# A change to a kernel

A Trainium2 kernel in raw Bass. Each change is traced through the code before it is run; then its result is given, and at the end why.

## The inputs

From the reference program:

~~~python
kernel_name = 'mk_seq_preln_d4_jaxref_r8_87b3b8'
~~~

The reference program's inputs, by name, type and shape:

~~~text
L0_attn_x: float32 [1, 2048, 128]
L0_attn_Wq: float32 [128, 128]
L0_attn_bq: float32 [128]
L0_attn_Wk: float32 [128, 128]
L0_attn_bk: float32 [128]
L0_attn_Wv: float32 [128, 128]
L0_attn_bv: float32 [128]
L0_attn_Wo: float32 [128, 128]
L0_attn_bo: float32 [128]
L0_ffn_W1: float32 [512, 128]
L0_ffn_W2: float32 [128, 512]
L0_ffn_ln_g: float32 [128]
L0_ffn_ln_b: float32 [128]
L0_ffn_router_W: float32 [64, 128]
L0_ffn_router_b: float32 [64]
L0_ffn_raw_U: float32 [64, 128]
L0_ffn_raw_V: float32 [64, 128]
L0_ffn_gamma: float32 [1, 1, 128]
L1_attn_Wq: float32 [128, 128]
L1_attn_bq: float32 [128]
L1_attn_Wk: float32 [128, 128]
L1_attn_bk: float32 [128]
L1_attn_Wv: float32 [128, 128]
L1_attn_bv: float32 [128]
L1_attn_Wo: float32 [128, 128]
L1_attn_bo: float32 [128]
L1_ffn_w1: float32 [128, 512]
L1_ffn_b1: float32 [512]
L1_ffn_w2: float32 [512, 128]
L1_ffn_b2: float32 [128]
L2_attn_Wq: float32 [128, 1024]
L2_attn_Wk: float32 [128, 256]
L2_attn_Wv: float32 [128, 256]
L2_attn_Wo: float32 [1024, 128]
L2_ffn_gate_w: float32 [128, 8]
L2_ffn_w1: float32 [8, 128, 512]
L2_ffn_b1: float32 [8, 512]
L2_ffn_w2: float32 [8, 512, 128]
L2_ffn_b2: float32 [8, 128]
L2_ffn_gamma: float32 [128]
L2_ffn_beta: float32 [128]
L3_attn_w_att_val: float32 [16, 8, 8]
L3_attn_wv_w: float32 [128, 128]
L3_attn_wv_b: float32 [128]
L3_attn_out_w: float32 [128, 128]
L3_attn_out_b: float32 [128]
L3_ffn_norm_scale: float32 [128]
L3_ffn_gate_w: float32 [128, 8]
L3_ffn_gate_b: float32 [8]
L3_ffn_mlp1_w: float32 [8, 128, 512]
L3_ffn_mlp1_b: float32 [8, 512]
L3_ffn_mlp2_w: float32 [8, 256, 128]
L3_ffn_mlp2_b: float32 [8, 128]
~~~

## The kernel

This version passes the check below. Parts that the changes do not touch are left out, as marked.

~~~python
from contextlib import ExitStack
import numpy as np
import concourse.bass as bass
from concourse import mybir
ALU = mybir.AluOpType
ACT = mybir.ActivationFunctionType
AX = mybir.AxisListType
F32 = mybir.dt.float32
BF16 = mybir.dt.bfloat16
F16 = mybir.dt.float16
P = 128
S = 2048
H = 16
CW = 512
CH = S // CW
# ... lines 16 to 21 left out
ONE_PAIR = float(np.array([0x3F803F80], np.uint32).view(np.float32)[0])
# ... lines 23 to 27 left out
    def sem(n):
        taken.append(nc.alloc_semaphore(f"{name}_{n}"))
        return taken[-1]
# ... lines 31 to 35 left out
class Shape:
    def __init__(self, wide, scale, ident, group, blocks, dtype, v_cols, v_dims, order, max_row0, max_scale,
                 max_banks, out_bank0, out_banks, o_rows, q_loads, k_loads):
        self.wide = wide
        self.scale = scale
        self.ident = ident
        self.group = group
        self.groups = H // group
# ... lines 44 to 56 left out
def attention_core(nc, psum, cfg, q_ring, k_res, xn, w_v, v_width, v_all, load_k, load_q, store_o, name):
    with ExitStack() as ctx:
        def sb(n, shape, dt):
            return ctx.enter_context(nc.sbuf_tensor(f"{name}_{n}", shape, dt))
        sem = stage_semaphores(nc, ctx, name)
# ... lines 62 to 77 left out
        k_loaded = [sem(f"k_loaded{g}") for g in range(cfg.groups)]
# ... lines 79 to 105 left out
        PER = P // cfg.v_cols
# ... lines 107 to 115 left out
        def _(pe):
# ... lines 117 to 146 left out
            def pv(h, kt, first):
# ... lines 148 to 151 left out
                for c in range(first, first + PER):
                    at = cfg.v_cols * (c % PER)
                    mm = nc.tensor.matmul(psum[at:at + cfg.v_cols, cfg.out_bank0 + c // PER, :], v_head[:, kt, :],
# ... lines 155 to 157 left out
            def sum_up(h, last=False):
                pe.wait_ge(dve_added, (h + 1) * (2 * (TT - 1)))
                pe.wait_ge(pool_added, (h + 1) * (2 * (TT - 1)))
                pe.wait_ge(max_copied, H if last else h + 2)
# ... lines 162 to 165 left out
            def head(h, ahead, first=False):
# ... lines 167 to 204 left out
            for g in range(1, cfg.groups):
# ... lines 206 to 210 left out
            head(0, 2, first=True)
            with pe.Fori(1, H - 2) as h:
                head(h, 2)
            head(H - 2, 1)
            head(H - 1, 0)
            for first in range(0, CH, PER):
                pv(H - 1, TT - 1, first)
            if cfg.wide:
                sum_up(H - 1, last=True)
        @block.scalar
        def _(act):
            for t in range(TT):
                act.wait_ge(v_ready, t + 1)
                nc.scalar.copy(v_all[:, t, :], psum[:, V_BANKS[t % 2], 0:v_width]).then_inc(v_copied, 1)
            def head(h):
                for kt in range(TT):
                    for c in range(CH):
# ... lines 228 to 234 left out
                        nc.scalar.activation(probs[:, CH * (kt % 2) + c, :], psum[:, c, :], ACT.Exp,
                                             scale=cfg.scale).then_inc(exp_done, 1)
            head(0)
            with act.Fori(1, H) as h:
                head(h)
# ... lines 240 to 249 left out
        def _(dve):
# ... lines 251 to 276 left out
            def head(h, ahead, first=False):
# ... lines 278 to 303 left out
            head(0, 2, first=True)
            with dve.Fori(1, H - 2) as h:
                head(h, 2)
            head(H - 2, 1)
            head(H - 1, 0)
            if cfg.wide:
                for c in range(2):
                    add_up(dve, nc.vector, H - 1, TT - 1, c, dve_added)
            copy_out(H - 1)
            if cfg.wide:
                copy_sum(H - 1)
        @block.gpsimd
        def _(pool):
# ... lines 317 to 329 left out
            def split_max(hm):
# ... lines 331 to 333 left out
                nc.gpsimd.tensor_tensor(max_parts[:, 0, :], max_row[:, :], scale_row[:, :],
                                        ALU.mult).then_inc(split_step, 1)
                nc.gpsimd.tensor_tensor(max_rest[:, :], max_row[:, :], scale_row[:, :],
                                        ALU.mult).then_inc(split_step, 1)
                pool.wait_ge(split_step, k + 2)
                nc.gpsimd.tensor_tensor(max_rest2[:, :], max_rest[:, :], max_parts[:, 0, :],
                                        ALU.subtract).then_inc(split_step, 1)
                pool.wait_ge(split_step, k + 3)
                nc.gpsimd.tensor_tensor(max_parts[:, 1, :], max_rest[:, :], max_parts[:, 0, :],
                                        ALU.subtract).then_inc(split_step, 1)
                pool.wait_ge(split_step, k + 4)
                nc.gpsimd.tensor_tensor(max_parts[:, 2, :], max_rest2[:, :], max_parts[:, 1, :],
                                        ALU.subtract).then_inc(split_step, 1)
# ... lines 347 to 350 left out
            def head(h, ahead):
# ... lines 352 to 360 left out
            head(0, 1)
            with pool.Fori(1, H - 1) as h:
                head(h, 1)
            head(H - 1, 0)
        @block.sync
        def _(sp):
            def put_max_rows(hm):
                sp.wait_ge(split_step, (hm + 1) * 5)
                for j in range(3):
                    dst = q_ring[cfg.max_row0 + j:cfg.max_row0 + j + 1,
                                 bass.ds((hm % 4) * (cfg.blocks * S) + (cfg.blocks - 1) * S, S)]
                    sp.dma_start(dst, max_parts[:, j, :]).then_inc(max_rows_in, 16)
# ... lines 373 to 388 left out
            for g in range(2, cfg.groups):
# ... lines 390 to 394 left out
            with sp.Fori(1, H - 3) as h:
# ... lines 396 to 398 left out
            for h in range(H - 3, H - 1):
                put_out(h - 1)
                put_max_rows(h + 1)
            put_out(H - 2)
            put_out(H - 1)
            sp.wait_ge(out_stored, H * 16 * CH)
            if cfg.wide:
                sp.wait_ge(sum_stored, H * 16)
def attend(nc, psum, ident, xn, w_v, v_width, v_all, q_ring, k_res, q_dram, k_dram, o_dram, wide, scale, name):
    if wide:
        order = [("max", 0), ("score", 0), ("score", 1), ("max", 1), ("score", 2), ("score", 3), ("max", 2),
                 ("pv", 0), ("max", 3), ("pv", 2)]
        cfg = Shape(wide=True, scale=scale, ident=ident, group=4, blocks=2, dtype=F16, v_cols=64, v_dims=64,
                    order=order, max_row0=64, max_scale=1.0 / MAX_UNIT, max_banks=(4, 7, 4, 7), out_bank0=5,
                    out_banks=2, o_rows=64, q_loads=3, k_loads=3)
        def load_q(sp, h, loaded):
            at = (h % 4) * (2 * S)
            rows = bass.ds(h * 64, 64)
            sp.dma_start(q_ring[:, bass.ds(at, S)], q_dram[:, rows, :]).then_inc(loaded, 16)
            sp.dma_start(q_ring[0:64, bass.ds(at + S, S)], q_dram[0:1, rows, :]).then_inc(loaded, 16)
            sp.dma_start(q_ring[64:67, bass.ds(at + S, S)], q_ring[96:99, bass.ds(at + S, S)]).then_inc(loaded, 16)
        def load_k(sp, g, loaded):
            at = g * 2 * S
            rows = slice(g * 64, g * 64 + 64)
            sp.dma_start(k_res[0:64, at:at + S], k_dram[0, rows, :]).then_inc(loaded, 16)
            sp.dma_start(k_res[64:128, at:at + S], k_dram[0, rows, :]).then_inc(loaded, 16)
            sp.dma_start(k_res[0:64, at + S:at + 2 * S], k_dram[1, rows, :]).then_inc(loaded, 16)
        def store_o(sp, h, c, src):
            if c is None:
                return sp.dma_start(o_dram[bass.ds(h, 1), 64, :], src)
            return sp.dma_start(o_dram[bass.ds(h, 1), 0:64, c * CW:(c + 1) * CW], src)
    else:
        order = [("max", 0), ("score", 0), ("score", 1), ("max", 1), ("score", 2), ("score", 3), ("max", 2),
                 ("max", 3), ("pv", 0)]
        cfg = Shape(wide=False, scale=scale, ident=ident, group=1, blocks=1, dtype=BF16, v_cols=32, v_dims=8,
                    order=order, max_row0=48, max_scale=1.0, max_banks=(4, 5, 4, 7), out_bank0=6,
                    out_banks=1, o_rows=9, q_loads=4, k_loads=3)
        def load_q(sp, h, loaded):
            at = (h % 4) * S
            rows = bass.ds(h * 8, 8)
            for part, n, r in ((0, 3, 0), (1, 2, 24), (2, 1, 40)):
                sp.dma_start(q_ring[r:r + 8 * n, bass.ds(at, S)],
                             q_dram[part:part + 1, rows, :].broadcast_to([n, 8, S])).then_inc(loaded, 16)
            sp.dma_start(q_ring[48:51, bass.ds(at, S)], q_ring[64:67, bass.ds(at, S)]).then_inc(loaded, 16)
        def load_k(sp, h, loaded):
            rows = slice(h * 8, h * 8 + 8)
            for n, r in ((3, 0), (2, 24), (1, 40)):
                sp.dma_start(k_res[r:r + 8 * n, h * S:(h + 1) * S],
                             k_dram[0:n, rows, :]).then_inc(loaded, 16)
        def store_o(sp, h, c, src):
            return sp.dma_start(o_dram[bass.ds(h, 1), :, c * CW:(c + 1) * CW], src)
    attention_core(nc, psum, cfg, q_ring, k_res, xn, w_v, v_width, v_all, load_k, load_q, store_o, name)
def normalise(nc, psum, name, src, dst, mean_w, pick, eps, centre=True, gain=None, shift=None):
    with ExitStack() as ctx:
        def sb(n, shape, dt=F32):
            return ctx.enter_context(nc.sbuf_tensor(f"{name}_{n}", shape, dt))
        sem = stage_semaphores(nc, ctx, name)
        centred = sb("centred", [P, S]) if centre else src
        squares = sb("squares", [P, S])
        spread = sb("spread", [P, CW])
        scale = sb("scale", [P, CW])
        eps_col = sb("eps_col", [P, 1])
        affine = sb("affine", [P, 2])
        affine_in = sem("affine_in")
        eps_set = sem("eps_set")
        mean_ready = sem("mean_ready")
        centred_ready = sem("centred_ready")
        squares_ready = sem("squares_ready")
        var_ready = sem("var_ready")
        spread_ready = sem("spread_ready")
        scale_ready = sem("scale_ready")
# ... lines 470 to 475 stand in the diff
        @block.sync
        def _(sp):
            if gain is not None:
                sp.dma_start(affine[:, 0:1], gain).then_inc(affine_in, 16)
                if shift is not None:
                    sp.dma_start(affine[:, 1:2], shift).then_inc(affine_in, 16)
        @block.tensor
        def _(pe):
            if centre:
                for c in range(CH):
                    nc.tensor.matmul(psum[:, c, :], mean_w[:, :], part(src, c), start=True,
                                     stop=True).then_inc(mean_ready, 1)
            for c in range(CH):
# ... lines 489 to 500 stand in the diff
                if centre:
                    act.wait_ge(centred_ready, c + 1)
                nc.scalar.activation(part(squares, c), part(centred, c), ACT.Square).then_inc(squares_ready, 1)
            act.wait_ge(eps_set, 1)
            act.wait_ge(var_ready, CH)
            nc.scalar.activation(spread[:, :], psum[:, VAR_BANK, :], ACT.Sqrt,
                                 bias=eps_col[:, :]).then_inc(spread_ready, 1)
        @block.vector
        def _(dve):
            nc.vector.memset(eps_col[:, :], eps).then_inc(eps_set, 1)
            if centre:
                for c in range(CH):
                    dve.wait_ge(mean_ready, c + 1)
# ... lines 514 to 535 stand in the diff
    q_half = q_ring.shape[1] // 2
    engine.memset(q_ring[:, n * q_half:(n + 1) * q_half].bitcast(F32), 0.0).then_inc(done, 1)
    eng.wait_ge(done, 1)
    if wide:
        for i, at in enumerate(range(n * half + S, (n + 1) * half, 2 * S)):
            engine.memset(k_res[64:P, at:at + S], MAX_UNIT).then_inc(done, 1)
            eng.wait_ge(done, i + 2)
    else:
        engine.memset(k_res[:, n * half:(n + 1) * half].bitcast(F32), ONE_PAIR).then_inc(done, 1)
def project(nc, psum, name, xn, jobs, w_loads, rope, w_v, w_v_dram, rings=None, mean_w=None, exp_scale=None,
            q_jobs=0):
    J = len(jobs)
    narrow = exp_scale is None
    R = 5 if J % 5 == 0 else 4
    n_parts = 3 if narrow else 2
    LOW_LAG = 2
    with ExitStack() as ctx:
        def sb(n, shape, dt=F32):
            return ctx.enter_context(nc.sbuf_tensor(f"{name}_{n}", shape, dt))
        sem = stage_semaphores(nc, ctx, name)
        w = sb("w", [P, J, P])
        b = sb("b", [P, J])
        w_in = sem("w_in")
        if rope is not None:
            w_turned = sb("w_turned", [P, J, P])
            b_turned = sb("b_turned", [P, J])
            cos = sb("cos", [P, S])
            sin = sb("sin", [P, S])
            by_cos = sb("by_cos", [P, R, CW])
            by_sin = sb("by_sin", [P, R, CW])
        value = sb("value", [P, R, CW])
        if narrow:
            rest = sb("rest", [P, R, CW])
        else:
            squares = sb("squares", [P, J, P])
            bound = sb("bound", [P, 2])
            power = sb("power", [P, 2])
            inverse = sb("inverse", [P, 2])
            unit = sb("unit", [P, 2])
            factor = sb("factor", [P, 2])
            both = sb("both", [P, 1])
# ... lines 577 to 580 left out
        parts = sb("parts", [P, R, n_parts, CW], BF16 if narrow else F16)
# ... lines 582 to 585 left out
        rest_ready = sem("rest_ready")
# ... lines 587 to 619 left out
        if rope is not None:
            loads += [(w_turned[:, first:first + n, :], turned) for first, n, src, turned in w_loads]
        if narrow:
            loads += [(b[:, j:j + 1], jobs[j][0]) for j in range(J)]
            if rope is not None:
                loads += [(b_turned[:, j:j + 1], jobs[j][1]) for j in range(J)]
        @block.sync
        def _(sp):
            for dst, src in loads:
                sp.dma_start(dst, src).then_inc(w_in, 16)
            if rope is not None:
# ... lines 631 to 634 left out
            def store(c, n):
                sp.wait_ge(low_ready, count(c, n + 1))
                sp.dma_start(jobs[n % J][2][:, :, bass.ds(c * CW, CW)].rearrange("n p w -> p n w"),
                             parts[:, slot(c, n), :, :]).then_inc(stored[slot(c, n)], 16)
# ... lines 639 to 642 left out
        def _(pe):
            pe.wait_ge(w_in, 16 * len(loads))
# ... lines 645 to 652 left out
            def matmul(c, n):
                after(pe, turned_done if rope is not None else value_ready, count(c, n - 1))
                x_c = xn[:, bass.ds(c * CW, CW)]
                mm = nc.tensor.matmul(psum[:, n % 2, :], w[:, n, :], x_c, start=True, stop=True)
                if rope is not None:
                    mm = nc.tensor.matmul(psum[:, 2 + n % 2, :], w_turned[:, n, :], x_c, start=True, stop=True)
                mm.then_inc(proj_ready, 1)
            over_values(pe, [(matmul, 0)])
        @block.scalar
        def _(act):
            act.wait_ge(w_in, 16 * len(loads))
            if not narrow:
                nc.scalar.activation(squares[:, :, :], w[:, :, :], ACT.Square).then_inc(squares_ready, 1)
                act.wait_ge(step, 2)
                nc.scalar.activation(bound[:, :], bound[:, :], ACT.Sqrt, scale=2.0 * P * P).then_inc(root_ready, 1)
# ... lines 668 to 672 left out
            def high(c, n):
                act.wait_ge(value_ready, count(c, n + 1))
                after(act, stored[slot(c, n)], turns(c, n) * 16)
                nc.scalar.copy(parts[:, slot(c, n), 0, :], value[:, slot(c, n), :]).then_inc(high_ready, 1)
            def mid(c, n):
                act.wait_ge(rest_ready, count(c, n + 1))
                nc.scalar.copy(parts[:, slot(c, n), 1, :], rest[:, slot(c, n), :]).then_inc(mid_ready, 1)
            over_values(act, ([(biased, 0)] if rope is None else []) + [(high, 0)] + ([(mid, 1)] if narrow else []))
        @block.vector
        def _(dve):
            if rings is not None:
                preset(dve, nc.vector, *rings, not narrow, 0, dve_set)
            if not narrow:
# ... lines 686 to 695 left out
                link(nc.vector.tensor_scalar(inverse[:, :], bound[:, :], 1e-15, None, ALU.max))
                link(nc.vector.reciprocal(power[:, :], inverse[:, :]))
                link(nc.vector.tensor_scalar(unit[:, :].bitcast(mybir.dt.uint32), power[:, :].bitcast(mybir.dt.uint32),
                                             0x7F800000, None, ALU.bitwise_and))
                link(nc.vector.tensor_scalar(factor[:, :], unit[:, :], QK_BOUND, None, ALU.mult))
                link(nc.vector.tensor_tensor(both[:, :], factor[:, 0:1], factor[:, 1:2], ALU.mult))
                link(nc.vector.reciprocal(exp_scale[:, :], both[:, :]))
                link(nc.vector.tensor_scalar(exp_scale[:, :], exp_scale[:, :], 0.125, None, ALU.mult))
                for t in (w, w_turned):
                    for k, at in ((0, slice(0, q_jobs)), (1, slice(q_jobs, J))):
                        nc.vector.tensor_scalar(t[:, at, :], t[:, at, :], factor[:, k:k + 1], None,
                                                ALU.mult).then_inc(weights_ready, 1)
            dve.wait_ge(w_in, 16 * len(loads))
            if rope is not None:
                dve.wait_ge(tables_in, 32)
            def turn(c, n):
                dve.wait_ge(proj_ready, count(c, n + 1))
                after(dve, value_ready, count(c, n - R + 1))
                at = bass.ds(c * CW, CW)
                for dst, bank, bias, table in ((by_cos, n % 2, b, cos), (by_sin, 2 + n % 2, b_turned, sin)):
                    if narrow:
                        ins = nc.vector.scalar_tensor_tensor(dst[:, slot(c, n), :], psum[:, bank, :],
                                                             bias[:, n:n + 1], table[:, at], ALU.add, ALU.mult)
                    else:
                        ins = nc.vector.tensor_tensor(dst[:, slot(c, n), :], psum[:, bank, :], table[:, at], ALU.mult)
                ins.then_inc(turned_done, 1)
            def low(c, n):
                k = slot(c, n)
                if narrow:
                    dve.wait_ge(mid_ready, count(c, n + 1))
                    nc.vector.tensor_tensor(parts[:, k, 2, :], rest[:, k, :], parts[:, k, 1, :],
                                            ALU.subtract).then_inc(low_ready, 1)
                else:
                    dve.wait_ge(high_ready, count(c, n + 1))
                    nc.vector.tensor_tensor(parts[:, k, 1, :], value[:, k, :], parts[:, k, 0, :],
                                            ALU.subtract).then_inc(low_ready, 1)
            over_values(dve, [(turn, 0), (low, LOW_LAG)] if rope is not None else [(low, 0)])
        @block.gpsimd
        def _(pool):
            if rings is not None:
                preset(pool, nc.gpsimd, *rings, not narrow, 1, pool_set)
            def add(c, n):
                pool.wait_ge(turned_done, count(c, n + 1))
                after(pool, low_ready, count(c, n - R + 1))
                nc.gpsimd.tensor_tensor(value[:, slot(c, n), :], by_cos[:, slot(c, n), :], by_sin[:, slot(c, n), :],
                                        ALU.add).then_inc(value_ready, 1)
            def subtract(c, n):
                pool.wait_ge(high_ready, count(c, n + 1))
                nc.gpsimd.tensor_tensor(rest[:, slot(c, n), :], value[:, slot(c, n), :], parts[:, slot(c, n), 0, :],
                                        ALU.subtract).then_inc(rest_ready, 1)
            steps = [(add, 0)] if rope is not None else []
            if narrow:
                steps.append((subtract, 1))
            over_values(pool, steps)
def project_out(nc, psum, name, o_dram, d, w_dram, b_dram, b_v_dram, spread_dram, x):
    groups = H * d // P
    per = P // d
    SPLIT = P // H
    with ExitStack() as ctx:
        def sb(n, shape, dt=F32):
            return ctx.enter_context(nc.sbuf_tensor(f"{name}_{n}", shape, dt))
        sem = stage_semaphores(nc, ctx, name)
        w = sb("w", [P, groups, P])
# ... lines 759 to 768 stand in the diff
        consts_in = sem("consts_in")
        w_in = sem("w_in")
        o_in = [sem(f"o_in{g}") for g in range(groups)]
# ... lines 772 to 777 stand in the diff
        bias_ready = sem("bias_ready")
        b_ready = sem("b_ready")
        x_ready = sem("x_ready")
        n_loads = 1 if b_dram is None else 3
        block = ctx.enter_context(nc.Block())
        @block.sync
        def _(sp):
            sp.dma_start(sums[:, :], o_dram[:, d, :].rearrange("h (a t) -> h a t", a=SPLIT)).then_inc(sums_in, 16)
            sp.dma_start(w[:, :, :], w_dram).then_inc(consts_in, 16)
# ... lines 787 to 793 stand in the diff
        def _(pool):
# ... lines 795 to 812 stand in the diff
                after(pe, o_ready, n - 1)
                nc.tensor.matmul(psum[:, n % 2, :], spread[:, g * P:(g + 1) * P],
                                 inverse_row[:, c * CW:(c + 1) * CW], start=True, stop=True).then_inc(spread_ready, 1)
            def out(n):
                c, g = units[n]
                pe.wait_ge(o_ready, n + 1)
                nc.tensor.matmul(psum[:, CH + c, :], w[:, g, :], o_unit[:, n % 2, :],
                                 start=g == 0, stop=g == groups - 1).then_inc(y_part, 1)
            spread_sums(0)
            for n in range(len(units)):
                if n + 1 < len(units):
                    spread_sums(n + 1)
                out(n)
        @block.vector
# ... lines 827 to 832 stand in the diff
                dve.wait_ge(bias_ready, 1)
                dve.wait_ge(consts_in, 16 * n_loads)
                nc.vector.tensor_tensor(b_all[:, :], psum[:, 3, 0:1], b[:, :], ALU.add).then_inc(b_ready, 1)
            n = 0
            for c in range(CH):
                for g in range(groups):
                    dve.wait_ge(o_in[g], 16)
                    dve.wait_ge(spread_ready, n + 1)
                    after(dve, y_part, n - 1)
                    nc.vector.tensor_tensor(o_unit[:, n % 2, :], o[:, g, c * CW:(c + 1) * CW], psum[:, n % 2, :],
                                            ALU.mult).then_inc(o_ready, 1)
                    n += 1
            dve.wait_ge(b_ready, 1)
            for c in range(CH):
                dve.wait_ge(y_part, groups * (c + 1))
                at = slice(c * CW, (c + 1) * CW)
                nc.vector.scalar_tensor_tensor(x[:, at], psum[:, CH + c, :], b_all[:, 0:1], x[:, at],
                                               ALU.add, ALU.add).then_inc(x_ready, 1)
def mlp(nc, psum, name, xn, w1_dram, b1_dram, w2_dram, b2_dram, x):
    HB = 4
    with ExitStack() as ctx:
        def sb(n, shape, dt=F32):
            return ctx.enter_context(nc.sbuf_tensor(f"{name}_{n}", shape, dt))
        sem = stage_semaphores(nc, ctx, name)
        w1 = sb("w1", [P, HB * P])
        w2 = sb("w2", [P, HB, P])
        b1 = sb("b1", [P, HB])
        b2 = sb("b2", [P, 1])
        hidden = sb("hidden", [P, HB, CW])
        w_in = sem("w_in")
        b_clear = sem("b_clear")
        h_ready = sem("h_ready")
        h_done = sem("h_done")
        y_ready = sem("y_ready")
        y_part = sem("y_part")
        x_ready = sem("x_ready")
        loads = [(w1[:, :], w1_dram), (w2[:, :, :], w2_dram)]
        if b1_dram is not None:
# ... lines 871 to 873 left out
        def _(sp):
            for dst, src in loads:
                sp.dma_start(dst, src).then_inc(w_in, 16)
        @block.tensor
        def _(pe):
            pe.wait_ge(w_in, 16 * len(loads))
# ... lines 880 to 893 left out
        def _(act):
            act.wait_ge(w_in, 16 * len(loads))
            if b1_dram is None:
# ... lines 897 to 906 left out
        def _(dve):
            dve.wait_ge(w_in, 16 * len(loads))
            if b1_dram is None:
# ... lines 910 to 912 left out
            for c in range(CH):
                dve.wait_ge(y_part, HB * (c + 1))
                at = slice(c * CW, (c + 1) * CW)
                nc.vector.scalar_tensor_tensor(x[:, at], psum[:, CH + c, :], b2[:, 0:1], x[:, at],
                                               ALU.add, ALU.add).then_inc(x_ready, 1)
def route(nc, psum, name, t, w_dram, b_dram, E, gates_t, ident, kind):
    with ExitStack() as ctx:
        def sb(n, shape, dt=F32):
            return ctx.enter_context(nc.sbuf_tensor(f"{name}_{n}", shape, dt))
        sem = stage_semaphores(nc, ctx, name)
# ... lines 923 to 936 left out
        w_in = sem("w_in")
# ... lines 938 to 946 left out
        n_loads = 1 + (b_dram is not None)
        block = ctx.enter_context(nc.Block())
        @block.sync
        def _(sp):
            sp.dma_start(w[:, :], w_dram).then_inc(w_in, 16)
            if b_dram is not None:
                sp.dma_start(b[:, :], b_dram.partition_broadcast(P)).then_inc(w_in, 16)
# ... lines 954 to 958 left out
        def _(pe):
            pe.wait_ge(w_in, 16 * n_loads)
# ... lines 961 to 969 left out
        def _(dve):
# ... lines 971 to 975 left out
            dve.wait_ge(w_in, 16 * n_loads)
            for i in range(TT):
                dve.wait_ge(logit_ready, i + 1)
                if b_dram is None:
# ... lines 980 to 985 left out
            if kind == "latent":
                link(nc.vector.tensor_scalar(t1[:, :, :], logits[:, :, :], 10.0, -10.0, ALU.min, ALU.max))
                link(nc.vector.tensor_scalar(t2[:, :, :], t1[:, :, :], -1.0, None, ALU.mult))
# ... lines 989 to 993 left out
                link(nc.vector.reciprocal(gates[:, :, :], logits[:, :, :]))
                link(nc.vector.tensor_tensor(logits[:, :, :], t2[:, :, :], gates[:, :, :], ALU.mult))
                dve.wait_ge(act_out, 2)
                link(nc.vector.tensor_tensor(t2[:, :, :], logits[:, :, :], t3[:, :, :], ALU.mult))
# ... lines 998 to 1006 left out
                link(nc.vector.tensor_tensor(t2[:, :, :], t1[:, :, :], t3[:, :, :], ALU.mult))
# ... lines 1008 to 1010 left out
                link(nc.vector.reciprocal(col3[:, :], col2[:, :]))
                dve.wait_ge(act_out, 3)
                link(nc.vector.tensor_tensor(col2[:, :], col3[:, :], index_f[:, :, 0], ALU.mult))
                nc.vector.tensor_tensor(gates[:, :, :], t2[:, :, :],
                                        col2[:, :].unsqueeze(2).broadcast_to(full), ALU.mult).then_inc(gates_ready, 1)
            else:
                link(nc.vector.tensor_reduce(col[:, :], logits[:, :, :], AX.X, ALU.max))
                nc.vector.tensor_tensor(t1[:, :, :], logits[:, :, :], col[:, :].unsqueeze(2).broadcast_to(full),
                                        ALU.subtract).then_inc(act_in, 1)
                dve.wait_ge(act_out, 1)
                chosen = logits
                if kind == "probs":
                    link(nc.vector.tensor_reduce(col2[:, :], t2[:, :, :], AX.X, ALU.add))
                    link(nc.vector.reciprocal(col3[:, :], col2[:, :]))
                    link(nc.vector.tensor_tensor(t3[:, :, :], t2[:, :, :],
                                                 col3[:, :].unsqueeze(2).broadcast_to(full), ALU.mult))
# ... lines 1027 to 1041 left out
                link(nc.vector.tensor_tensor(t1[:, :, :], logits[:, :, :], t2[:, :, :], ALU.mult))
                link(nc.vector.tensor_reduce(col2[:, :], t1[:, :, :], AX.X, ALU.add))
                link(nc.vector.reciprocal(col3[:, :], col2[:, :]))
                nc.vector.tensor_tensor(gates[:, :, :], t1[:, :, :],
                                        col3[:, :].unsqueeze(2).broadcast_to(full), ALU.mult).then_inc(gates_ready, 1)
# ... lines 1047 to 1061 left out
def latent(nc, psum, name, xn, u_t_dram, u_dram, v_dram, gamma_dram, gates_t, x):
    E = 64
    with ExitStack() as ctx:
        def sb(n, shape, dt=F32):
            return ctx.enter_context(nc.sbuf_tensor(f"{name}_{n}", shape, dt))
        sem = stage_semaphores(nc, ctx, name)
# ... lines 1068 to 1072 left out
        inverse = sb("inverse", [E, 2])
        both = sb("both", [E, 1])
        gamma = sb("gamma", [P, 1])
        mixed = sb("mixed", [E, CH, CW])
        w_in = sem("w_in")
# ... lines 1078 to 1086 left out
        def _(sp):
            for dst, src in ((u_t[:, :], u_t_dram), (uv[:, 0, :], u_dram), (uv[:, 1, :], v_dram),
                             (gamma[:, :], gamma_dram)):
                sp.dma_start(dst, src).then_inc(w_in, 16)
        @block.tensor
        def _(pe):
            pe.wait_ge(w_in, 64)
# ... lines 1094 to 1105 left out
        def _(dve):
# ... lines 1107 to 1111 left out
            dve.wait_ge(w_in, 64)
            link(nc.vector.tensor_tensor(squares[:, :, :], uv[:, :, :], uv[:, :, :], ALU.mult))
# ... lines 1114 to 1116 left out
            link(nc.vector.reciprocal(inverse[:, :], length[:, :]))
            link(nc.vector.tensor_tensor(both[:, :], inverse[:, 0:1], inverse[:, 1:2], ALU.mult))
            for c in range(CH):
                dve.wait_ge(h_ready, c + 1)
                nc.vector.scalar_tensor_tensor(mixed[:, c, :], psum[0:E, c, :], both[:, 0:1],
                                               gates_t[0:E, c * CW:(c + 1) * CW], ALU.mult,
                                               ALU.mult).then_inc(mixed_ready, 1)
            for c in range(CH):
                dve.wait_ge(y_ready, c + 1)
                at = slice(c * CW, (c + 1) * CW)
                nc.vector.scalar_tensor_tensor(x[:, at], psum[:, CH + c, :], gamma[:, 0:1], x[:, at],
                                               ALU.mult, ALU.add).then_inc(x_ready, 1)
def experts(nc, psum, name, t, residual, gates_t, gates_dram, w1_dram, b1_dram, w2_dram, b2_dram, x, kind):
    E, HB = 8, 4
    OB = 4 if kind == "gelu" else 2
    with ExitStack() as ctx:
        def sb(n, shape, dt=F32):
            return ctx.enter_context(nc.sbuf_tensor(f"{name}_{n}", shape, dt))
        sem = stage_semaphores(nc, ctx, name)
# ... lines 1136 to 1148 left out
        w_in = [sem(f"w_in{e}") for e in range(E)]
# ... lines 1150 to 1175 left out
        def _(sp):
# ... lines 1177 to 1179 left out
            for e in range(E):
                sp.dma_start(w1[:, e, :], w1_dram[:, e, :]).then_inc(w_in[e], 16)
                sp.dma_start(w2[:, e, :, :], w2_dram[:, e, :, :]).then_inc(w_in[e], 16)
# ... lines 1183 to 1190 left out
        def _(pe):
# ... lines 1192 to 1198 left out
            def chunk(c):
# ... lines 1200 to 1203 left out
                for e in range(E):
                    pe.wait_ge(w_in[e], 32)
# ... lines 1206 to 1220 left out
        def _(act):
            act.wait_ge(b_in, 32)
            def gate_half(c, k):
                act.wait_ge(glu_ready, c * NY + (k + 1))
                after(act, h_done, c * NY + (k - 3))
                nc.scalar.activation(sig[:, k % 4, :], glu[:, k % 4, :], ACT.Sigmoid,
                                     scale=1.702).then_inc(sig_ready, 1)
            def chunk(c):
                for e in range(E):
# ... lines 1230 to 1236 left out
                    else:
                        for j in range(2):
# ... lines 1239 to 1241 left out
                            for i, dst in ((0, glu), (1, lin)):
                                b = e * HB + 2 * i + j
                                act.wait_ge(h_ready, c * NH + (2 * k + i + 1))
                                nc.scalar.activation(dst[:, k % 4, :], psum[:, (2 * k + i) % 4, :], ACT.Identity,
# ... lines 1246 to 1252 left out
        def _(dve):
            dve.wait_ge(b_in, 32)
            def take(c, e):
# ... lines 1256 to 1258 left out
                nc.vector.tensor_tensor(gated[:, e % 2, :], psum[:, 4 + e % 2, :], gate[:, e, :],
                                        ALU.mult).then_inc(y_taken, 1)
            def chunk(c):
                at = bass.ds(c * CW, CW)
                dve.wait_ge(bias_ready, c + 1)
                after(dve, total_step, c * E)
                nc.vector.tensor_tensor(extra[:, :], psum[:, 6, :], residual[:, at],
                                        ALU.add).then_inc(extra_ready, 1)
                for e in range(E):
                    if kind == "swiglu":
                        for j in range(2):
# ... lines 1270 to 1279 left out
                            nc.vector.scalar_tensor_tensor(prod[:, k % 4, :], lin[:, k % 4, :], 1.0,
                                                           glu[:, k % 4, :], ALU.add, ALU.mult
# ... lines 1282 to 1288 left out
        def _(pool):
# ... lines 1290 to 1300 left out
            def chunk(c):
                for e in range(E):
                    if kind == "swiglu":
                        for j in range(2):
# ... lines 1305 to 1308 left out
                            nc.gpsimd.tensor_tensor(hidden[:, k % 4, :], prod[:, k % 4, :], sig[:, k % 4, :],
                                                    ALU.mult).then_inc(h_done, 1)
# ... lines 1311 to 1314 left out
                at = bass.ds(c * CW, CW)
                pool.wait_ge(total_step, (c + 1) * E)
                nc.gpsimd.tensor_tensor(x[:, at], x[:, at], total[:, :], ALU.add).then_inc(x_ready, 1)
            over_chunks(pool, chunk)
def block_stack(nc, a, out):
    with ExitStack() as ctx:
        psum = ctx.enter_context(nc.psum_tensor("psum", [P, 8, CW], F32))
# ... lines 1322 to 1325 left out
        pick = ctx.enter_context(nc.sbuf_tensor("pick", [P, CH * P], F32))
# ... lines 1327 to 1331 left out
        def narrow_attention(n, jobs, w_loads, rope, q_ring, k_res, q_dram, k_dram, rings=None):
            o_dram = dram(f"o{n}", (H, 9, S))
            with nc.sbuf_tensor(f"v_all{n}", [P, TT, P], F32) as v_all, \
                    nc.sbuf_tensor(f"w_v{n}", [P, P], F32) as w_v:
# ... lines 1336 to 1338 left out
            project_out(nc, psum, f"out{n}", o_dram, 8, a[f"l{n}_wo"], a[f"l{n}_bo"], a[f"l{n}_bv"],
                        a["spread_narrow"], x)
        with nc.sbuf_tensor("q_ring", [P, 4 * S], BF16) as q_ring, nc.sbuf_tensor("k_res", [P, H * S], BF16) as k_res:
            with nc.Block() as block:
                @block.sync
                def _(sp):
                    for c in range(CH):
                        at = slice(c * CW, (c + 1) * CW)
                        sp.dma_start(x[:, at], a["x_t"][:, at]).then_inc(loaded, 16)
                    sp.dma_start(ident[:, :], a["identity"]).then_inc(loaded, 16)
                    sp.dma_start(pick[:, :], a["pick"]).then_inc(loaded, 16)
# ... lines 1350 to 1357 left out
            normalise(nc, psum, "norm0a", x, xn, mean_w, pick, 1e-5)
# ... lines 1359 to 1361 left out
            normalise(nc, psum, "norm0f", x, xn, mean_w, pick, 1e-5)
            with nc.sbuf_tensor("gates0", [64, S], F32) as gates_t:
                with nc.sbuf_tensor("router_in0", [P, S], F32) as router_in:
                    normalise(nc, psum, "norm0r", xn, router_in, mean_w, pick, 1e-5, gain=a["l0_ln_g"],
# ... lines 1366 to 1370 left out
            normalise(nc, psum, "norm1a", x, xn, mean_w, pick, 1e-5)
# ... lines 1372 to 1375 left out
            normalise(nc, psum, "norm1f", x, xn, mean_w, pick, 1e-5)
            mlp(nc, psum, "mlp1", xn, a["l1_w1"], a["l1_b1"], a["l1_w2"], a["l1_b2"], x)
        normalise(nc, psum, "norm2a", x, xn, mean_w, pick, 1e-5)
        q, k, o = dram("q2", (2, 8 * P, S), F16), dram("k2", (2, 2 * P, S), F16), dram("o2", (H, 65, S))
# ... lines 1380 to 1382 left out
        with nc.sbuf_tensor("v_all2", [P, TT, 2 * P], F32) as v_all, \
                nc.sbuf_tensor("w_v2", [P, 2 * P], F32) as w_v, nc.sbuf_tensor("exp_scale", [P, 1], F32) as exp_scale, \
                nc.sbuf_tensor("q_ring2", [P, 4 * 2 * S], F16) as q_ring, \
                nc.sbuf_tensor("k_res2", [P, 4 * 2 * S], F16) as k_res:
# ... lines 1387 to 1389 left out
        project_out(nc, psum, "out2", o, 64, a["l2_wo"], None, None, a["spread_wide"], x)
        normalise(nc, psum, "norm2f", x, xn, mean_w, pick, 1e-5)
        with nc.sbuf_tensor("gates2", [8, S], F32) as gates_t, nc.sbuf_tensor("expert_in2", [P, S], F32) as t:
            normalise(nc, psum, "norm2e", xn, t, mean_w, pick, 1e-5, gain=a["l2_gamma"], shift=a["l2_beta"])
            route(nc, psum, "route2", t, a["l2_gate"], None, 8, gates_t, ident, "probs")
            experts(nc, psum, "moe2", t, xn, gates_t, dram("gates2_dram", (8, S)), a["l2_w1"], a["l2_b1"], a["l2_w2"],
                    a["l2_b2"], x, "gelu")
        with nc.sbuf_tensor("q_ring3", [P, 4 * S], BF16) as q_ring, nc.sbuf_tensor("k_res3", [P, H * S], BF16) as k_res:
            normalise(nc, psum, "norm3a", x, xn, mean_w, pick, 1e-5)
            q, k = dram("q3", (3, P, S), BF16), dram("k3", (3, P, S), BF16)
            narrow_attention(3, [(a["zero_col"], None, q), (a["zero_col"], None, k)],
                             [(0, 1, a["l3_wq"], None), (1, 1, a["identity"], None)], None, q_ring, k_res, q, k,
                             (q_ring, k_res))
        normalise(nc, psum, "norm3f", x, xn, mean_w, pick, 1e-5)
        with nc.sbuf_tensor("gates3", [8, S], F32) as gates_t, nc.sbuf_tensor("expert_in3", [P, S], F32) as t:
            normalise(nc, psum, "norm3e", xn, t, mean_w, pick, 1e-5, centre=False, gain=a["l3_norm"])
            route(nc, psum, "route3", t, a["l3_gate"], a["l3_gate_b"], 8, gates_t, ident, "logits")
            experts(nc, psum, "moe3", t, xn, gates_t, dram("gates3_dram", (8, S)), a["l3_w1"], a["l3_b1"], a["l3_w2"],
                    a["l3_b2"], x, "swiglu")
        stored = ctx.enter_context(nc.semaphore("stored"))
        with nc.Block() as block:
            @block.sync
            def _(sp):
                sp.dma_start(out, x[:, :]).then_inc(stored, 16)
                sp.wait_ge(stored, 16)
def rope_tables(dim, rows, turn):
    inv = (1.0 / 10000.0 ** (np.arange(0, dim, 2, dtype=np.float32) / np.float32(dim))).astype(np.float32)
    angle = np.outer(inv, np.arange(S, dtype=np.float32)).astype(np.float32)
    d = np.arange(rows) % dim
    sign = np.where(turn(d), np.float32(-1), np.float32(1))[:, None]
    angle = angle[d % (dim // 2)]
    return np.cos(angle).astype(np.float32), (np.sin(angle) * sign).astype(np.float32)
def layout(i):
    def rows(w):
        return np.ascontiguousarray(w)
    def col(b):
        return rows(np.reshape(b, (P, 1)))
    a = {"x_t": rows(i["L0_attn_x"][0].T), "identity": np.eye(P, dtype=np.float32),
# ... lines 1428 to 1435 stand in the diff
            a[f"l{n}_b{s}"] = col(i[f"L{n}_attn_b{s}"])
    a["l0_w1"] = rows(i["L0_ffn_W1"].T)
    a["l0_w2"] = rows(i["L0_ffn_W2"].T.reshape(4, P, P).transpose(1, 0, 2))
    a["l0_ln_g"], a["l0_ln_b"] = col(i["L0_ffn_ln_g"]), col(i["L0_ffn_ln_b"])
    a["l0_router"], a["l0_router_b"] = rows(i["L0_ffn_router_W"].T), i["L0_ffn_router_b"]
    a["l0_u_t"], a["l0_u"], a["l0_v"] = rows(i["L0_ffn_raw_U"].T), i["L0_ffn_raw_U"], i["L0_ffn_raw_V"]
    a["l0_gamma"] = col(i["L0_ffn_gamma"])
    pair = np.arange(P) ^ 1
    for s in "qk":
        a[f"l1_w{s}_turned"] = rows(i[f"L1_attn_W{s}"][pair].T)
        a[f"l1_b{s}_turned"] = col(i[f"L1_attn_b{s}"][pair])
    a["l1_cos"], a["l1_sin"] = rope_tables(8, P, lambda d: d % 2 == 0)
    a["l1_w1"] = i["L1_ffn_w1"]
    a["l1_b1"] = rows(i["L1_ffn_b1"].reshape(4, P).T)
    a["l1_w2"] = rows(i["L1_ffn_w2"].reshape(4, P, P).transpose(1, 0, 2))
    a["l1_b2"] = col(i["L1_ffn_b2"])
    for s in "qkv":
        a[f"l2_w{s}"] = i[f"L2_attn_W{s}"]
    for s, n in (("q", 1024), ("k", 256)):
        a[f"l2_w{s}_turned"] = rows(i[f"L2_attn_W{s}"][:, np.arange(n) ^ 32])
    a["l2_cos"], a["l2_sin"] = rope_tables(64, P, lambda d: d < 32)
    a["l2_wo"] = rows(i["L2_attn_Wo"].reshape(8, P, P).transpose(1, 0, 2))
    a["l2_gamma"], a["l2_beta"], a["l2_gate"] = col(i["L2_ffn_gamma"]), col(i["L2_ffn_beta"]), i["L2_ffn_gate_w"]
    a["l2_w1"] = rows(i["L2_ffn_w1"].transpose(1, 0, 2))
    a["l2_b1"] = rows(i["L2_ffn_b1"].reshape(8, 4, P).transpose(2, 0, 1).reshape(P, 32))
    a["l2_w2"] = rows(i["L2_ffn_w2"].reshape(8, 4, P, P).transpose(2, 0, 1, 3))
    a["l2_b2"] = i["L2_ffn_b2"]
    wq = np.zeros((P, P), np.float32)
    for n in range(H):
        wq[8 * n:8 * n + 8, 8 * n:8 * n + 8] = i["L3_attn_w_att_val"][n]
    a["l3_wq"] = wq
    a["l3_wv"], a["l3_bv"] = rows(i["L3_attn_wv_w"].T), col(i["L3_attn_wv_b"])
    a["l3_wo"], a["l3_bo"] = rows(i["L3_attn_out_w"].T), col(i["L3_attn_out_b"])
    a["l3_norm"], a["l3_gate"], a["l3_gate_b"] = col(i["L3_ffn_norm_scale"]), i["L3_ffn_gate_w"], i["L3_ffn_gate_b"]
    halves = np.concatenate([np.arange(0, 512, 2), np.arange(1, 512, 2)])
    a["l3_w1"] = rows(i["L3_ffn_mlp1_w"][:, :, halves].transpose(1, 0, 2))
# ... lines 1472 to 1475 left out
def kernel(**inputs):
# ... lines 1477 to 1480 left out
    for name, value in layout({k: np.asarray(v) for k, v in inputs.items()}).items():
        value = np.ascontiguousarray(value)
# ... lines 1483 to 1488 left out
    return np.ascontiguousarray(r.results[0]["out_y_t"].T)[None]
~~~

## The check

Each version is built for the chip and then run in the instruction-level simulator with its race detector on. The run must end, and the outputs must be finite and agree with the reference within bounds. A version can fail by a data race, a semaphore race, a deadlock, NaN or inf, wrong values, a read of memory that it has not written, or a refusal by the build. The simulator fills memory that was never written with NaN and refuses most reads of bytes that still belong to an earlier tile. The race detector takes semaphore waits and drains, with what follows from them, as order. Queue order serves between TensorE's matmuls and transposes, except in the row-tile case below; on another engine it does not order a compute instruction's write after an earlier compute instruction's read, whatever the distance. It also counts as data races, when nothing orders them, two engines on one PSUM bank and 32-partition quadrant, reads included; two matmuls from different row tiles of one tiling mode into one bank and quadrant; and two Pool instructions in which different Q7 cores both read or both write the same 16 partitions, the cores being counted from each operand's start partition. A wait on an engine's compute instruction covers its earlier compute instructions. Most reads of SBUF or PSUM bytes last written under another tensor's name are refused, padding included.

## Change 1, to the kernel above

~~~diff
--- before.py
+++ after.py
@@ -470,6 +470,8 @@
         picked = sem("picked")
         unit_ready = sem("unit_ready")
         VAR_BANK = CH
+        def half(k):
+            return slice(k * CW // 2, (k + 1) * CW // 2)
         block = ctx.enter_context(nc.Block())
         def part(t, c):
             return t[:, c * CW:(c + 1) * CW]
@@ -489,12 +491,13 @@
                 pe.wait_ge(squares_ready, c + 1)
                 nc.tensor.matmul(psum[32 * c:32 * c + 32, VAR_BANK, :], mean_w[:, 0:32], part(squares, c),
                                  start=True, stop=True).then_inc(var_ready, 1)
-            pe.wait_ge(scale_ready, 1)
-            for c in range(CH):
-                if centre:
-                    pe.wait_ge(centred_ready, c + 1)
-                nc.tensor.matmul(psum[:, c, :], pick[:, c * P:(c + 1) * P], scale[:, :], start=True,
-                                 stop=True).then_inc(picked, 1)
+            if centre:
+                pe.wait_ge(centred_ready, CH)
+            for k in range(2):
+                pe.wait_ge(scale_ready, k + 1)
+                for c in range(CH):
+                    nc.tensor.matmul(psum[:, c, half(k)], pick[:, c * P:(c + 1) * P], scale[:, half(k)],
+                                     start=True, stop=True).then_inc(picked, 1)
         @block.scalar
         def _(act):
             for c in range(CH):
@@ -514,22 +517,26 @@
                     nc.vector.tensor_tensor(part(centred, c), part(src, c), psum[:, c, :],
                                             ALU.subtract).then_inc(centred_ready, 1)
             dve.wait_ge(spread_ready, 1)
-            nc.vector.reciprocal(scale[:, :], spread[:, :]).then_inc(scale_ready, 1)
+            for k in range(2):
+                nc.vector.reciprocal(scale[:, half(k)], spread[:, half(k)]).then_inc(scale_ready, 1)
             if gain is not None:
                 dve.wait_ge(affine_in, 16 if shift is None else 32)
             if centre:
                 dve.wait_ge(centred_ready, CH)
-            for c in range(CH):
-                dve.wait_ge(picked, c + 1)
-                if gain is None:
-                    nc.vector.tensor_tensor(part(dst, c), part(centred, c), psum[:, c, :],
-                                            ALU.mult).then_inc(unit_ready, 1)
-                else:
-                    nc.vector.scalar_tensor_tensor(part(dst, c), part(centred, c), affine[:, 0:1], psum[:, c, :],
-                                                   ALU.mult, ALU.mult).then_inc(unit_ready, 1)
+            for k in range(2):
+                for c in range(CH):
+                    at = slice(c * CW + half(k).start, c * CW + half(k).stop)
+                    dve.wait_ge(picked, k * CH + (c + 1))
+                    if gain is None:
+                        nc.vector.tensor_tensor(dst[:, at], centred[:, at], psum[:, c, half(k)],
+                                                ALU.mult).then_inc(unit_ready, 1)
+                    else:
+                        nc.vector.scalar_tensor_tensor(dst[:, at], centred[:, at], affine[:, 0:1],
+                                                       psum[:, c, half(k)], ALU.mult, ALU.mult
+                                                       ).then_inc(unit_ready, 1)
             if shift is not None:
                 for c in range(CH):
-                    dve.wait_ge(unit_ready, c + 1)
+                    dve.wait_ge(unit_ready, CH + c + 1)
                     nc.vector.tensor_scalar(part(dst, c), part(dst, c), affine[:, 1:2], None, ALU.add)
 def preset(eng, engine, q_ring, k_res, wide, n, done):
     half = k_res.shape[1] // 2
@@ -759,10 +766,13 @@
         b = sb("b", [P, 1])
         b_v = sb("b_v", [P, 1])
         b_all = sb("b_all", [P, 1])
-        spread = sb("spread", [P, groups * P])
+        spread_f = sb("spread_f", [P, groups * P])
+        spread = sb("spread", [P, groups * P], BF16)
         sums = sb("sums", [P, S // SPLIT])
         inverse = sb("inverse", [P, S // SPLIT])
-        inverse_row = sb("inverse_row", [P, S])
+        rest = sb("rest", [P, 2, S // SPLIT])
+        parts = sb("parts", [P, 3, S // SPLIT], BF16)
+        inverse_row = sb("inverse_row", [P, S], BF16)
         o = sb("o", [P, groups, S])
         o_unit = sb("o_unit", [P, 2, CW])
         sums_in = sem("sums_in")
@@ -772,6 +782,9 @@
         rows_clear = sem("rows_clear")
         inverse_ready = sem("inverse_ready")
         inverse_in = sem("inverse_in")
+        part_ready = sem("part_ready")
+        rest_ready = sem("rest_ready")
+        spread_set = sem("spread_set")
         spread_ready = sem("spread_ready")
         o_ready = sem("o_ready")
         y_part = sem("y_part")
@@ -787,7 +800,7 @@
             if b_dram is not None:
                 sp.dma_start(b[:, :], b_dram).then_inc(consts_in, 16)
                 sp.dma_start(b_v[:, :], b_v_dram).then_inc(consts_in, 16)
-            sp.dma_start(spread[:, :], spread_dram).then_inc(w_in, 16)
+            sp.dma_start(spread_f[:, :], spread_dram).then_inc(w_in, 16)
             for g in range(groups):
                 sp.dma_start(o[:, g, :], o_dram[g * per:(g + 1) * per, 0:d, :]).then_inc(o_in[g], 16)
         @block.gpsimd
@@ -795,18 +808,20 @@
             nc.gpsimd.memset(inverse_row[:, :], 0.0).then_inc(rows_clear, 1)
         @block.scalar
         def _(act):
+            act.wait_ge(w_in, 16)
+            nc.scalar.copy(spread[:, :], spread_f[:, :]).then_inc(spread_set, 1)
             act.wait_ge(rows_clear, 1)
-            act.wait_ge(inverse_ready, 1)
-            act.dma_start(inverse_row[0:H, :].rearrange("h (a t) -> h a t", a=SPLIT),
-                          inverse[:, :]).then_inc(inverse_in, 16)
+            for k in range(3):
+                act.wait_ge(part_ready, k + 1)
+                act.dma_start(inverse_row[k * H:(k + 1) * H, :].rearrange("h (a t) -> h a t", a=SPLIT),
+                              parts[:, k, :]).then_inc(inverse_in, 16)
         @block.tensor
         def _(pe):
             pe.wait_ge(consts_in, 16 * n_loads)
             if b_dram is not None:
                 nc.tensor.matmul(psum[:, 3, 0:1], w[:, 0, :], b_v[:, :], start=True, stop=True).then_inc(bias_ready, 1)
-            pe.wait_ge(w_in, 16)
-            pe.wait_ge(rows_clear, 1)
-            pe.wait_ge(inverse_in, 16)
+            pe.wait_ge(spread_set, 1)
+            pe.wait_ge(inverse_in, 48)
             units = [(c, g) for c in range(CH) for g in range(groups)]
             def spread_sums(n):
                 c, g = units[n]
@@ -827,6 +842,15 @@
         def _(dve):
             dve.wait_ge(sums_in, 16)
             nc.vector.reciprocal(inverse[:, :], sums[:, :]).then_inc(inverse_ready, 1)
+            dve.wait_ge(inverse_ready, 1)
+            nc.vector.tensor_copy(parts[:, 0, :], inverse[:, :]).then_inc(part_ready, 1)
+            left = inverse[:, :]
+            for k in range(2):
+                dve.wait_ge(part_ready, k + 1)
+                nc.vector.tensor_tensor(rest[:, k, :], left, parts[:, k, :], ALU.subtract).then_inc(rest_ready, 1)
+                left = rest[:, k, :]
+                dve.wait_ge(rest_ready, k + 1)
+                nc.vector.tensor_copy(parts[:, k + 1, :], left).then_inc(part_ready, 1)
             if b_dram is None:
                 nc.vector.memset(b_all[:, :], 0.0).then_inc(b_ready, 1)
             else:
@@ -1428,8 +1452,9 @@
          "zero_col": np.zeros((P, 1), np.float32)}
     h = np.arange(P)[:, None]
     a["pick"] = np.repeat(h == 32 * np.arange(CH)[None, :], P, axis=1).astype(np.float32)
-    a["spread_narrow"] = (np.arange(P)[None, :] // 8 == h).astype(np.float32)
-    a["spread_wide"] = (np.arange(8 * P)[None, :] // 64 == h).astype(np.float32)
+    head = np.where(h < 3 * H, h % H, -1)
+    a["spread_narrow"] = (np.arange(P)[None, :] // 8 == head).astype(np.float32)
+    a["spread_wide"] = (np.arange(8 * P)[None, :] // 64 == head).astype(np.float32)
     for n in (0, 1):
         for s in "qkvo":
             a[f"l{n}_w{s}"] = rows(i[f"L{n}_attn_W{s}"].T)
~~~

### Trace

1. Hunks in order.
- Hunk 1, `normalise`: adds `half(k)`, the column slices 0:256 and 256:512.
- Hunk 2, PE: the pick matmuls become 2×4, each writing `psum[:, c, half(k)]` in banks 0..3. They are gated by `centred_ready >= 4` once and by `scale_ready >= k+1`. `picked` now counts to 8.
- Hunk 3, DVE: two reciprocals; eight multiplies that read `psum[:, c, half(k)]` after `picked >= k*4+c+1`; the shift pass waits on `unit_ready >= 4+c+1`.
- Hunk 4, `project_out`: new `spread_f` (F32), `rest`, `parts` (BF16); `spread` and `inverse_row` become BF16.
- Hunk 5: new semaphores `part_ready`, `rest_ready`, `spread_set`.
- Hunk 6: the DMA now loads `spread_f`.
- Hunk 7: ScalarE casts `spread_f` to `spread` and issues three DMAs into rows 0:16, 16:32 and 32:48 of `inverse_row`. PE waits on `spread_set >= 1` and `inverse_in >= 48`, and drops its waits on `w_in` and `rows_clear`.
- Hunk 8: DVE splits `inverse` into three BF16 parts.
- Hunk 9: the host tables `spread_narrow` and `spread_wide` repeat the head pattern on rows 0..47.

2. PE stream of hunk 2, by hand, with CW = 512 and CH = 4. After `scale_ready >= 1`: matmul 1 writes bank 0 columns 0:256, matmul 2 bank 1, matmul 3 bank 2, matmul 4 bank 3, taking `picked` to 1, 2, 3, 4. After `scale_ready >= 2`: matmul 5 writes bank 0 columns 256:512 (`picked` 5), matmul 6 bank 1, matmul 7 bank 2, matmul 8 bank 3 (`picked` 8). Each output covers all 128 partitions, so all four quadrants of its bank. The only waits between matmul 4 and matmul 5 are the single `pe.wait_ge(scale_ready, k + 1)` with k = 1.

3. DVE stream of hunk 3. Reciprocal k=0 brings `scale_ready` to 1 and reciprocal k=1 brings it to 2; both are issued before any multiply. Then multiply (k=0, c=0) waits for `picked >= 1` and reads bank 0 columns 0:256; (0,1) waits for 2 and reads bank 1; (0,3) waits for 4 and reads bank 3; (1,0) waits for 5 and reads bank 0 columns 256:512; (1,3) waits for 8. Every multiply waits for the matmul that wrote its own columns, so each read sees finished data.

4. Does anything order multiply (0,0) against matmul 5, both on bank 0? Multiply (0,0) is ordered only after matmul 1. Matmul 5 is ordered after the second reciprocal, through `scale_ready >= 2`. A wait on a DVE instruction covers DVE's earlier instructions, and multiply (0,0) comes later than that reciprocal. PE holds no wait on `unit_ready` in the printed PE lines of the diff, which run to the end of that engine's block. In the other direction, multiply (0,0) would need `picked >= 5` and asks for 1. The columns are disjoint, but the Trainium skill, "PSUM — Partial Sum Buffer", states that two engines on one bank and quadrant collide even at different addresses, and the check counts such a pair as a data race. A TensorE write and a VectorE read of bank 0 are therefore unordered.

5. How close are the two in time? When the second reciprocal completes, PE is released for matmul 5 to bank 0, and DVE moves straight on to multiply (0,0), whose `picked >= 1` is likely met already. The remaining DVE waits, `affine_in` and `centred_ready >= 4`, involve no PE instruction of the second half. The same gap exists for (0,1) against matmul 6, (0,2) against 7 and (0,3) against 8. The old code wrote each bank once and read it after `picked >= c+1`, so the pair is new. It appears already in `normalise(nc, psum, "norm0a", ...)`, the first stage after the loads.

6. Could `start=True` on matmul 5 spoil the first half of bank 0? The same page states that the first-matmul flag clears the written bits and leaves the data. Nothing accumulates on columns 0:256 afterwards, so the values survive.

7. Overwriting the means in banks 0..3: `pe.wait_ge(centred_ready, CH)` precedes matmul 1, and the four subtractions that read those banks give exactly 4 increments. That wait closes it. With `centre=False` the banks are not read earlier in the stage.

8. `scale[:, half(k)]` is read by PE after `scale_ready >= k+1`, the reciprocal that wrote that half. Both reciprocals follow `spread_ready >= 1`. The shift pass on chunk c needs multiplies (0,c) and (1,c); the latter is increment number 4+c+1, from 5 to 8, which matches `CH + c + 1` and covers the former.

9. The split in hunk 8. SPLIT = 8, so `inverse` is [128, 256]. The copy to `parts[:, 0]` follows `inverse_ready >= 1` and gives `part_ready` 1. Trip k=0: waits for 1, writes `rest[:, 0]`, waits `rest_ready >= 1`, writes `parts[:, 1]` (`part_ready` 2). Trip k=1: waits for 2, writes `rest[:, 1]` from `rest[:, 0]`, waits `rest_ready >= 2`, writes `parts[:, 2]` (3). Every same-engine read has its wait, all operands are in SBUF from partition 0, and all three parts are written under their own name.

10. ScalarE DMAs: DMA k waits for `part_ready >= k+1` and follows `rows_clear >= 1`. Source [128, 256] BF16 and destination [16, 8, 256] BF16 hold 32768 elements each, with no cast. The three destinations are disjoint rows. PE waits for 48, the full count of three DMAs, so no partial sum can meet it.

11. The removed PE waits. `w_in` is covered by `spread_set`, since the cast follows `act.wait_ge(w_in, 16)`. `rows_clear` is covered through `inverse_in >= 48`, since the DMAs are issued after that wait. The memset writes all 128 rows of `inverse_row`, so rows 48..127 read as zero.

12. Values of hunk 9: row h < 48 selects head h % 16, rows 48..127 hold -1 and match no column. The spread matmul sums the three parts of a head, with weights 0 and 1 exact in BF16. Both operands are BF16 with `start=True, stop=True` into F32 PSUM, and three BF16 parts carry about 24 bits. Space changes by a few KiB: `inverse_row` shrinks 4 KiB, while `rest`, `parts` and the BF16 `spread` add at most 5.5 KiB; the total cannot be formed from the printed lines.

13. Weighing. The `project_out` hunks close on their waits and give correct values. The one fault found is in steps 4 and 5: the first-half multiplies read banks 0..3 with no order against the second-half matmuls into the same banks and quadrants. The missing order holds on every schedule and arises in the first `normalise` call. The forecast is a data race of the PSUM bank kind.

Verdict before the run: it fails with a data race (chance of passing: 4 in 100).

### Result

The version failed with a data race.

~~~text
PsumBankConflict: PSUM bank conflict (core 0): PE WRITE(psum) and the earlier DVE READ(psum) both use PSUM bank 0, partitions 0-31, and nothing orders them: the earlier instruction is DVE instruction #11 and engine PE is only synchronized with DVE instructions through #10.
Prior Instruction I-141 : DVE TensorTensor wait:S[norm0a_picked]>=1 out=[dt.float32@xn_set:[[2048, 128], [1, 256]]] in=[dt.float32@norm0a_centred_set:[[2048, 128], [1, 256]], dt.float32@psum_set:[[4096, 128], [1, 256]]] op=AluOpType.mult  update:S[norm0a_unit_ready]++1
Current Instruction I-108 :  PE Matmult wait:S[norm0a_scale_ready]>=2 out=[dt.float32@psum_set+256:[[4096, 128], [1, 256]]] in=[dt.float32@norm0a_scale_set+256:[[512, 128], [1, 256]], dt.float32@pick_set:[[512, 128], [1, 128]]] start_tensor_calc=True stop_tensor_calc=True tile_size=(128, 128) tile_position=(0, 0)  update:S[norm0a_picked]++1
~~~

## Trying a fix

Step 4 found this: the message's PE I-108, released by `norm0a_scale_ready` >= 2, is its matmul 5, and DVE I-141 its multiply (0,0), on bank 0. The repair must order or separate the halves; banks 4 to 7 for `k = 1` need no added wait.

~~~diff
--- before.py
+++ after.py
@@ -497,5 +497,5 @@
                 pe.wait_ge(scale_ready, k + 1)
                 for c in range(CH):
-                    nc.tensor.matmul(psum[:, c, half(k)], pick[:, c * P:(c + 1) * P], scale[:, half(k)],
+                    nc.tensor.matmul(psum[:, CH * k + c, half(k)], pick[:, c * P:(c + 1) * P], scale[:, half(k)],
                                      start=True, stop=True).then_inc(picked, 1)
         @block.scalar
@@ -529,9 +529,9 @@
                     dve.wait_ge(picked, k * CH + (c + 1))
                     if gain is None:
-                        nc.vector.tensor_tensor(dst[:, at], centred[:, at], psum[:, c, half(k)],
+                        nc.vector.tensor_tensor(dst[:, at], centred[:, at], psum[:, CH * k + c, half(k)],
                                                 ALU.mult).then_inc(unit_ready, 1)
                     else:
                         nc.vector.scalar_tensor_tensor(dst[:, at], centred[:, at], affine[:, 0:1],
-                                                       psum[:, c, half(k)], ALU.mult, ALU.mult
+                                                       psum[:, CH * k + c, half(k)], ALU.mult, ALU.mult
                                                        ).then_inc(unit_ready, 1)
             if shift is not None:
~~~

The eight matmuls now take eight banks, and each multiply waits for the matmul into its own. The new risk is bank 4, which held the variances: ScalarE reads it before `spread_ready`, and both reciprocals and `scale_ready` follow, so matmul 5 is ordered after that read. Banks 5 to 7 are unused elsewhere in the printed lines of `normalise`. `project_out` has not yet run and could hide a second fault, but its waits close. Chance of passing: 91 in 100.

The patched version passed the check.

The pass confirms that no pick matmul shares a bank with an unordered read, and that `project_out` runs to correct values; the patched version was not run on a chip. The patch cures the fault and adds no wait, so both halves of the change stand. It gives up three more banks, 5 to 7, since bank 4 already held the variances: `normalise` now uses all eight. No hunk was run alone, so none is proven by itself.

## Why change 1 failed

The rule is in the Trainium skill, "PSUM — Partial Sum Buffer": two engines on one bank and quadrant must be ordered, even at disjoint columns. The kernel before the change had one pick matmul for each bank, and `dve.wait_ge(picked, c + 1)` put the read after that write.

A chip would be harmed too where the two overlap (not run): that page reports `PSUM_COLLISION` and mostly wrong data for the colliding reader.

The trace in hindsight. Steps 4 and 5 decided it, and their finding holds: step 4 named the pair and the limit of the wait, and step 5 placed it in `norm0a`, as the message does. Step 5's order of stages rested partly on left-out lines. Its sentence that the old code wrote each bank once is false where `centre` is set: a mean matmul writes bank `c` first, and `pe.wait_ge(centred_ready, c + 1)` put the pick matmul after the read of that mean. The pair of step 4 is new all the same. Step 12 left the space total open; the version was built and ran, so space sufficed. The failing run stopped before `project_out`; the patched version keeps those hunks and passed, which agrees with steps 9 to 12 in the simulator.

To carry over. When a matmul output is split by columns so that VectorE or ScalarE can start reading early, check whether a later matmul writes the same PSUM bank and quadrant, and find the wait that orders it against that read. Disjoint columns do not replace such a wait; a separate bank for each half does, provided that the bank's earlier uses by other engines are ordered too, as those of bank 4 are here.
